# A change to a kernel

A Trainium2 kernel in raw Bass. Each change is traced through the code before it is run; then its result is given, and at the end why.

## The inputs

The reference program's inputs, by name, type and shape:

~~~text
x: float32 [6250, 256]
src: int32 [200000]
dst: int32 [200000]
L0_gnn_W1: float32 [256, 512]
L0_gnn_a_src1: float32 [4, 128]
L0_gnn_a_dst1: float32 [4, 128]
L0_gnn_b1: float32 [512]
L0_gnn_prelu_w: float32 []
L0_gnn_W2: float32 [512, 256]
L0_gnn_a_src2: float32 [1, 256]
L0_gnn_a_dst2: float32 [1, 256]
L0_gnn_b2: float32 [256]
L0_mix_wq: float32 [256, 256]
L0_mix_wk: float32 [256, 256]
L0_mix_wv: float32 [256, 256]
L0_mix_wo: float32 [256, 256]
L0_mix_bo: float32 [256]
L0_mix_ln_k_g: float32 [64]
L0_mix_ln_k_b: float32 [64]
L0_mix_ln_v_g: float32 [64]
L0_mix_ln_v_b: float32 [64]
L0_ffn_Wg: float32 [256, 8]
L0_ffn_bg: float32 [8]
L0_ffn_W1: float32 [8, 256, 1024]
L0_ffn_b1: float32 [8, 1024]
L0_ffn_W2: float32 [8, 1024, 256]
L0_ffn_b2: float32 [8, 256]
~~~

## The kernel

This version passes the check below. Parts that the changes do not touch are left out, as marked.

~~~python
from contextlib import ExitStack
import concourse.bass as bass
from concourse import mybir
ALU = mybir.AluOpType
ACT = mybir.ActivationFunctionType
F32 = mybir.dt.float32
I32 = mybir.dt.int32
BF16 = mybir.dt.bfloat16
AX_X = mybir.AxisListType.X
P = 128
N = 6250
D = 256
DK = D // P
NT = -(-N // P)
NP = NT * P
LAST = N - (NT - 1) * P
U = 7
TRIPS = NT // U
UPARTS = ((0, 4), (4, U))
assert TRIPS * U == NT
EDGES = 200000
TPS = 2
# ... lines 23 to 26 left out
HEADS1 = 4
F1 = 512
MIX_HEADS = 8
HD = 64
EPS = 1e-5
SLOPE = 0.2
# ... lines 33 to 37 left out
SP = SJ * P
CS = 10
# ... lines 40 to 42 left out
GROUP = 4
CGROUPS = CT // GROUP
BLOCK_ROW = 2 * TPS * P + 2
HALF_ROW = 264
ROW1 = 2 * HALF_ROW
ROW2 = HALF_ROW
# ... lines 49 to 53 left out
NEXP = 8
# ... lines 55 to 57 left out
class Memory:
    program = None
    def __init__(self, nc, ctx, stage):
        self.nc, self.ctx, self.stage = nc, ctx, stage
        self.sems = []
        self.starts = []
        Memory.program = Memory.program or ctx
    def sb(self, name, shape, dt=F32):
        return self.ctx.enter_context(self.nc.sbuf_tensor(f"{self.stage}_{name}", shape, dt))
    def ps(self, name, shape, dt=F32):
        return self.ctx.enter_context(self.nc.psum_tensor(f"{self.stage}_{name}", shape, dt))
    def swdge_sem(self, name):
        self.sems.append(self.program.enter_context(self.nc.semaphore(f"{self.stage}_{name}")))
        return self.sems[-1]
    def sem(self, name, starts=0):
        self.sems.append(self.ctx.enter_context(self.nc.semaphore(f"{self.stage}_{name}")))
        self.starts.append((self.sems[-1], starts))
        return self.sems[-1]
    def clear_semaphores(self):
        with self.nc.Block() as block:
            @block.sync
            def _(sp):
                for sem in self.sems:
                    sp.sem_clear(sem)
                for sem, starts in self.starts:
                    if starts:
                        sp.sem_inc(sem, starts)
def after(engine, sem, n):
    engine.wait_ge(sem, n + 1)
def part_of(j):
    return 0 if j < UPARTS[0][1] else 1
def spread(ap, axis, n):
    shape = list(ap.shape)
    return ap.unsqueeze(axis).to_broadcast(shape[:axis] + [n] + shape[axis:])
def by_head(ap, heads, f):
    parts = ap.shape[-1] // HALF_ROW
    of = ap.rearrange("p (a c) -> p a c", a=parts)[:, :, 0:heads * (f + 1)]
    return of.rearrange("p a (h f) -> p a h f", h=heads)
def constants(nc, k):
    with nc.sbuf_tensor("node_i", [P, NT], I32) as node_i, nc.sbuf_tensor("count_i", [P, P], I32) as count_i, nc.Block() as block:
        @block.gpsimd
        def _(pool):
            nc.gpsimd.memset(k["ident"][:, :], 0.0)
            nc.gpsimd.memset(k["ones"][:, :], 1.0)
            nc.gpsimd.memset(k["zeros"][:, :], 0.0)
            nc.gpsimd.iota(node_i[:, :], [[P, NT]], base=0, channel_multiplier=1)
            nc.gpsimd.iota(count_i[:, :], [[1, P]], base=0, channel_multiplier=0)
            pool.drain()
            nc.gpsimd.affine_select(out=k["ident"][:, :], in_=k["ident"][:, :], compare_op=ALU.not_equal, fill=1.0,
                                    base=0, pattern=[[-1, P]], channel_multiplier=1)
            nc.gpsimd.tensor_copy(k["node"][:, :], node_i[:, :])
            nc.gpsimd.tensor_copy(k["count"][:, :], count_i[:, :])
def first_pass(nc, k, d):
    with ExitStack() as ctx:
# ... lines 112 to 114 left out
        avec = m.sb("avec", [P, 2 * HEADS1, P])
        aprod = m.sb("aprod", [P, HEADS1, P])
# ... lines 117 to 125 left out
        h_out = m.sb("h_out", [P, U, ROW1])
# ... lines 127 to 160 left out
        pH = m.ps("pH", [P, 2, F1])
# ... lines 162 to 168 left out
        XPARTS = [(c, min(c + XP, NT)) for c in range(0, NT, XP)]
# ... lines 170 to 172 left out
        weights_in = m.sem("weights_in")
        weights_ready = m.sem("weights_ready")
        stats_done = m.sem("stats_done")
        root_done = m.sem("root_done")
        normed = m.sem("normed")
        turned = m.sem("turned")
        turned_out = m.sem("turned_out")
        multiplied = m.sem("multiplied")
        h_copied = m.sem("h_copied")
        a_copied = m.sem("a_copied")
        row_ready = m.sem("row_ready")
        tails_cleared = m.sem("tails_cleared")
# ... lines 185 to 205 left out
        with nc.Block() as block:
# ... lines 207 to 236 left out
                        sp.dma_start(d["h1"].rearrange("(t p) c -> p t c", p=P)[:, tiles, :], h_out[:, lo:hi, :]).then_inc(stored[s], 16)
# ... lines 238 to 243 left out
            def _(pool):
                nc.gpsimd.iota(window_i[:, :], [[1, NW]], base=1, channel_multiplier=0)
                pool.drain()
                nc.gpsimd.tensor_copy(window[:, :], window_i[:, :])
                pool.drain()
                pool.sem_inc(window_ready, 1)
                pool.wait_ge(run_row_ready, 1)
                pool.indirect_dma_start(run_i[:, :], None, d["dst"].rearrange("(r c) -> r c", c=C),
                                        bass.IndirectOffsetOnAxis(ap=row_i[:, 0:1], axis=0)).then_inc(run_in, 16)
                pool.wait_ge(walk_ready, 1)
                for j in range(SJ):
                    pool.indirect_dma_start(edges[:, j, :], None, d["edges"],
                                            bass.IndirectOffsetOnAxis(ap=etile_i[:, j:j + 1], axis=0)).then_inc(edges_in, 16)
# ... lines 257 to 286 left out
            def _(dve):
# ... lines 288 to 308 left out
                def attention_weights():
                    dve.wait_ge(weights_in, 16 * WLOADS)
                    for kk in range(DK):
                        for s in range(2):
                            nc.vector.tensor_tensor(aprod[:, :, :], w1[:, kk, :].rearrange("p (h f) -> p h f", f=P),
                                                    avec[:, s * HEADS1:(s + 1) * HEADS1, :], ALU.mult)
                            dve.drain()
                            nc.vector.tensor_reduce(wa[:, kk, s * HEADS1:(s + 1) * HEADS1], aprod[:, :, :], AX_X, ALU.add)
                            dve.drain()
                    dve.sem_inc(weights_ready, 1)
# ... lines 319 to 354 left out
                    nc.vector.tensor_scalar(diag[:, :], k["ident"][:, 0:NW], rowend[:, 0:1], None, ALU.mult).then_inc(ends_ready, 1)
# ... lines 356 to 404 left out
                def copy_table(q):
# ... lines 406 to 408 left out
                    to = (meta[:, 0, steps, :], meta[:, 1, steps, :], index[:, steps, :])[n]
# ... lines 410 to 434 left out
                    nc.vector.tensor_copy(k["attn1"][:, t, :], pA[:, t % 2, 0:2 * HEADS1]).then_inc(a_copied, 1)
# ... lines 436 to 440 left out
            def _(pe):
                def turn(t):
                    pe.wait_ge(normed, t + 1)
                    for kk in range(DK):
                        last = nc.tensor.transpose(pT[:, t % 2, kk * P:(kk + 1) * P], xn[:, t % U, kk * P:(kk + 1) * P],
                                                   k["ident"][:, :])
                    last.then_inc(turned, 1)
# ... lines 448 to 453 left out
                        nc.tensor.transpose(turned_w, at_window[:, :], k["ident"][:, :]).then_inc(windows_turned, 1)
# ... lines 455 to 487 left out
def walk_pass(nc, k, d, layer, H, A, F, attn, acc, table):
    HP = H // A
    FH = F // H
    OUT = HP * (FH + 2)
    WIDE = OUT + HP
    RS = 2 if H > 1 else 3
# ... lines 494 to 496 left out
    HA = H - 1 if H > 1 else H
    RK = H * (CT + 1)
    SPREAD = 3 * 2 * H
    AHEAD = RS * CS
# ... lines 501 to 504 left out
    with ExitStack() as ctx:
# ... lines 506 to 512 left out
        goal = m.sb("goal", [P, CS, 3, 2 * H], BF16)
# ... lines 514 to 532 left out
        if mixing:
# ... lines 534 to 558 left out
            pS = m.ps("pS", [P, 2, P])
# ... lines 560 to 585 left out
        peak = pC[:, 196:196 + RK]
# ... lines 587 to 594 left out
        rows_in = [m.swdge_sem(f"rows_in{r}") for r in range(RS)]
# ... lines 596 to 610 left out
        weights_ready = m.sem("weights_ready")
# ... lines 612 to 615 left out
        multiplied = m.sem("multiplied", starts=AHEAD)
# ... lines 617 to 647 left out
        with nc.Block() as block:
            @block.sync
            def _(sp):
# ... lines 651 to 658 left out
                def load_goals(n, i, r):
                    sp.wait_ge(tables_in[r % IS], tables_of(i, r))
                    sp.sem_inc(part_seen, 1)
                    at = windows_of(mybir.EngineType.SP, r)
                    for s in range(CS):
                        sp.dma_start(goal[:, s, :, :], target[:, at[s], :, :]).then_inc(goals_in, 16)
                def load_resets(n, r):
                    of = d["resets"].rearrange("s u w e -> (s u) (w e)")
# ... lines 667 to 674 left out
                def mix_loads():
# ... lines 676 to 681 left out
                    for s in range(2):
                        rows = slice(s * HD, (s + 1) * HD)
# ... lines 684 to 738 left out
            def _(pool):
                def gather(c, i, r):
                    pool.wait_ge(index_in[r % TS], index_of(i, r))
                    for s in range(CS):
                        pool.wait_ge(multiplied, c * CS + s + 1)
                        pool.sem_inc(index_seen, 1)
                        for t in range(s * TPS, (s + 1) * TPS):
                            pool.indirect_dma_start(ring[:, r % RS, t, :], None, table,
                                                    bass.IndirectOffsetOnAxis(ap=index[:, r % TS, t:t + 1], axis=0)).then_inc(rows_in[r % RS], 16)
                loop(gather)(pool)
            @block.scalar
            def _(act):
# ... lines 751 to 760 left out
                def scale(c, i, r, s):
                    act.wait_ge(weights_ready, c + 1)
                    for t in range(s * TPS, (s + 1) * TPS):
                        for h in range(HA):
                            at = h // HP * HALF_ROW + h % HP * (FH + 1)
# ... lines 766 to 786 left out
            def _(pe):
# ... lines 788 to 801 left out
                    nc.tensor.transpose(terms_t, best[:, :, :].rearrange("p h t -> p (h t)"), k["ident"][:, :]).then_inc(best_turned, 1)
# ... lines 803 to 805 left out
                    nc.tensor.matmul(ends_ahead, ahead_max[:, P - 1:P], k["ident"][0:RK, 0:RK], start=True, stop=True)
                    nc.tensor.matmul(ends_back, back_max[:, 0:1], k["ident"][0:RK, 0:RK], start=True, stop=True).then_inc(ends_out, 1)
# ... lines 808 to 873 left out
                    nc.tensor.transpose(peak, full_max[:, :], k["ident"][0:RK, 0:RK]).then_inc(peaks_turned, 1)
                def multiply(c, i, r, s):
# ... lines 876 to 915 left out
            def _(dve):
# ... lines 917 to 947 left out
                def normalise(t):
                    dve.wait_ge(rooted, t + 1)
                    nc.vector.reciprocal(srec[:, :], sroot[:, :])
                    dve.drain()
                    if t >= 1:
                        dve.wait_ge(sums_taken, t)
                    nc.vector.tensor_tensor(kvn[:, :].rearrange("p (h e) -> p h e", e=HD), pKV[:, :].rearrange("p (h e) -> p h e", e=HD),
                                            spread(srec[:, :], 2, HD), ALU.mult).then_inc(kv_normed, 1)
                def mean_of_outer():
# ... lines 957 to 959 left out
                        nc.vector.tensor_tensor(diag[:, :], pR[:, D + q * P:D + (q + 1) * P], k["ident"][:, :], ALU.mult)
# ... lines 961 to 971 left out
                    for q in range(2):
                        for s in range(2):
                            rows = slice(s * HD, (s + 1) * HD)
# ... lines 975 to 1013 left out
                def terms(n, i, r):
# ... lines 1015 to 1018 left out
                    own = terms_of(r).rearrange("p (t a) h -> p a h t", a=A)
# ... lines 1020 to 1067 left out
                def ratios(n, i, r):
# ... lines 1069 to 1071 left out
                    if HA < H:
                        at = HA // HP * HALF_ROW + HA % HP * (FH + 1) + FH
                        nc.vector.tensor_copy(weight_k, ring[:, r % RS, :, at])
                        dve.drain()
                def scale(c, i, r, g):
                    if HA < H:
                        at = HA // HP * HALF_ROW + HA % HP * (FH + 1)
                        rows = ring[:, r % RS, g * GROUP:(g + 1) * GROUP, at:at + FH]
                        nc.vector.tensor_tensor(rows, rows, spread(weight_k[:, g * GROUP:(g + 1) * GROUP], 2, FH), ALU.mult).then_inc(dve_scaled, 1)
                def add(c, i, r, s, w):
# ... lines 1082 to 1084 left out
                    to = acc[:, w, :, :]
# ... lines 1086 to 1096 left out
                def chunk(c, i, r):
# ... lines 1098 to 1101 left out
                    at = windows_of(mybir.EngineType.DVE, r)
# ... lines 1103 to 1136 left out
                    if n:
                        ratios(*n)
                        hits(*n, 0)
                        scale(*n, 0)
                    add(c, i, r, 8, at[8])
                    add(c, i, r, 9, at[9])
# ... lines 1143 to 1150 left out
                gaps(0, 0, 0)
                hits(0, 0, 0, 0)
                ratios(0, 0, 0)
# ... lines 1154 to 1206 stand in the diff
    with ExitStack() as ctx:
# ... lines 1208 to 1348 stand in the diff
        PICKS = 4
        base = m.sb("base", [P, 3, U, D])
        rows = m.sb("rows", [P, 3, U, ROW2])
# ... lines 1352 to 1360 left out
        wg = m.sb("wg", [P, DK, NEXP])
        bg = m.sb("bg", [P, NEXP])
# ... lines 1363 to 1370 left out
        valid = m.sb("valid", [P, NT])
        tri = m.sb("tri", [P, P])
        before = m.sb("before", [P, NT, NEXP])
        total = m.sb("total", [P, NT, NEXP])
# ... lines 1375 to 1387 left out
        empty = m.sb("empty", [P, TT])
        pT = m.ps("pT", [P, 2, 512])
        pG = m.ps("pG", [P, 2, 512])
# ... lines 1391 to 1396 stand in the diff
        self_weighed = m.sem("self_weighed")
        self_added = m.sem("self_added")
        x1_ready = m.sem("x1_ready")
# ... lines 1400 to 1415 left out
        gate_ready = m.sem("gate_ready")
        gate_stored = m.sem("gate_stored")
        m.clear_semaphores()
# ... lines 1419 to 1427 stand in the diff
                        sp.wait_ge(self_added, (g - 2) * U)
                        sp.wait_ge(y_ready, (g - 2) * U)
                        sp.wait_ge(x1_stored[g % 3], 16 * (g // 3))
                    sp.dma_start(base[:, g % 3, :, :], d["base"].rearrange("(t p) c -> p t c", p=P)[:, tiles, :]).then_inc(base_in[g % 3], 16)
                    sp.dma_start(rows[:, g % 3, :, :], d["h2"].rearrange("(t p) c -> p t c", p=P)[:, tiles, :]).then_inc(base_in[g % 3], 16)
                def store_x1(g):
                    sp.wait_ge(x1_ready, (g + 1) * U)
                    if g < TRIPS - 1:
# ... lines 1436 to 1439 left out
                                     base[:, g % 3, 0:U - 1, :]).then_inc(x1_stored[g % 3], 16)
                        sp.dma_start(d["out"][(NT - 1) * P:N, :], base[0:LAST, g % 3, U - 1, :]).then_inc(x1_stored[g % 3], 16)
                def store_y(g):
# ... lines 1443 to 1448 stand in the diff
                    if g >= 1:
                        store_y(g - 1)
                    if g + 2 < TRIPS:
                        load_rows(g + 2)
                store_y(TRIPS - 1)
                sp.wait_ge(gate_ready, 1)
                sp.dma_start(d["y"].rearrange("(t p) c -> p t c", p=P)[:, :, D:], gate[:, :, :]).then_inc(gate_stored, 16)
                for q in range(3):
                    sp.wait_ge(x1_stored[q], 16 * (len(range(q, TRIPS, 3)) + (q == (TRIPS - 1) % 3)))
                for q in range(2):
                    sp.wait_ge(y_stored[q], 16 * len(range(q, TRIPS, 2)))
                sp.wait_ge(gate_stored, 16)
            @block.gpsimd
            def _(pool):
                nc.gpsimd.memset(tri[:, :], 1.0)
                pool.drain()
                nc.gpsimd.affine_select(out=tri[:, :], in_=tri[:, :], compare_op=ALU.is_gt, fill=0.0,
                                        base=0, pattern=[[1, P]], channel_multiplier=-1)
                pool.drain()
                pool.sem_inc(tri_ready, 1)
                for t in range(NT):
                    g, j = t // U, t % U
                    pool.wait_ge(self_weighed, t + 1)
                    nc.gpsimd.tensor_tensor(base[:, g % 3, j, :], rows[:, g % 3, j, 0:D], base[:, g % 3, j, :], ALU.add).then_inc(self_added, 1)
            @block.scalar
            def _(act):
                def root(g):
                    tiles = slice(g * U, (g + 1) * U)
                    act.wait_ge(stats_done, g + 1)
                    nc.scalar.activation(half[:, tiles], var[:, tiles], ACT.Sqrt, bias=eps[:, 0:1]).then_inc(root_done, 1)
                def norm(t):
# ... lines 1480 to 1485 left out
                    nc.scalar.activation(y[:, g % 2, j, :], base[:, g % 3, j, :], ACT.Identity, bias=shift[:, t:t + 1],
                                         scale=rstd[:, t:t + 1]).then_inc(y_ready, 1)
                def copy_turned(t):
# ... lines 1489 to 1491 left out
                    nc.scalar.copy(yT[:, t % 2, :, :].rearrange("p k n -> p (k n)"), pT[:, t % 2, 0:D]).then_inc(yT_ready, 1)
                def weigh(t):
                    g, j = t // U, t % U
# ... lines 1495 to 1500 stand in the diff
                for g in range(TRIPS):
                    norm(g * U)
                    norm(g * U + 1)
                    for j in range(U):
                        copy_turned(g * U + j)
                        if j + 2 < U:
                            norm(g * U + j + 2)
                        if g + 2 < TRIPS:
                            weigh((g + 2) * U + j)
                        if j == 2 and g + 1 < TRIPS:
                            root(g + 1)
                act.wait_ge(gap_ready, 1)
                nc.scalar.activation(best[:, :], best[:, :], ACT.Exp).then_inc(gap_done, 1)
            @block.tensor
            def _(pe):
                pe.wait_ge(loads_in, 48)
                def turn(t):
                    g, j = t // U, t % U
                    pe.wait_ge(y_ready, t + 1)
                    if t >= 2:
                        pe.wait_ge(yT_ready, t - 1)
                    for kk in range(DK):
                        last = nc.tensor.transpose(pT[:, t % 2, kk * P:(kk + 1) * P], y[:, g % 2, j, kk * P:(kk + 1) * P], k["ident"][:, :])
                    last.then_inc(y_turned, 1)
# ... lines 1525 to 1547 left out
            def _(dve):
                nc.vector.memset(eps[:, :], EPS)
                nc.vector.memset(ones_row[:, :], 1.0)
                def residual(g):
# ... lines 1552 to 1554 left out
                        nc.vector.scalar_tensor_tensor(out=base[:, g % 3, j, :], in0=acc[:, t, 0, 0:D], scalar=k["rdenom"][:, t, 0:1],
                                                       in1=base[:, g % 3, j, :], op0=ALU.mult, op1=ALU.add).then_inc(x1_ready, 1)
# ... lines 1557 to 1562 left out
                    nc.vector.tensor_tensor(half[:, tiles], stats[:, tiles, 1], stats[:, tiles, 4], ALU.subtract)
# ... lines 1564 to 1574 left out
                    nc.vector.scalar_tensor_tensor(out=shift[:, tiles], in0=mean[:, tiles], scalar=-0.5, in1=rstd[:, tiles],
                                                   op0=ALU.mult, op1=ALU.mult).then_inc(scale_ready, 1)
                def keep_logits(g):
# ... lines 1578 to 1583 stand in the diff
                for g in range(1, TRIPS):
                    residual(g)
# ... lines 1586 to 1588 left out
                keep_logits(TRIPS - 2)
                keep_logits(TRIPS - 1)
# ... lines 1591 to 1593 left out
                for s, to in enumerate((first, second)):
                    nc.vector.tensor_reduce(top[:, s, :], logits[:, :, :], AX_X, ALU.max)
                    dve.drain()
                    nc.vector.tensor_tensor(code[:, :, :], logits[:, :, :], spread(top[:, s, :], 2, NEXP), ALU.is_equal)
                    dve.drain()
                    nc.vector.tensor_tensor(code[:, :, :], code[:, :, :], spread(rank8[:, :], 1, NT), ALU.mult)
# ... lines 1600 to 1608 left out
                nc.vector.tensor_tensor(best[:, :], top[:, 1, :], top[:, 0, :], ALU.subtract).then_inc(gap_ready, 1)
                nc.vector.tensor_tensor(work[:, :, :], first[:, :, :], second[:, :, :], ALU.add)
                dve.drain()
                nc.vector.tensor_tensor(work[:, :, :], work[:, :, :], spread(valid[:, :], 2, NEXP), ALU.mult).then_inc(chosen, 1)
# ... lines 1613 to 1698 left out
def expert_pass(nc, k, d):
    HC = HID // P
    SX = 6
    SZ = 2
    with ExitStack() as ctx:
        m = Memory(nc, ctx, "expert")
        w1 = m.sb("w1", [P, NEXP, DK, HID])
        w2 = m.sb("w2", [P, NEXP, HC, D])
        b1 = m.sb("b1", [P, NEXP, HC])
        b2 = m.sb("b2", [P, NEXP, D])
        xin = m.sb("xin", [P, SX, YROW])
        total = m.sb("total", [P, SZ, D])
# ... lines 1711 to 1715 left out
        pH = m.ps("pH", [P, 2, 512])
        pG = m.ps("pG", [P, HC, P])
        pO = m.ps("pO", [P, 2, 512])
        bias_in = m.sem("bias_in")
        weights_in = [m.sem(f"weights_in{e}") for e in range(NEXP)]
        experts_in = m.sem("experts_in")
        x_in = [m.swdge_sem(f"x_in{j}") for j in range(SX)]
        x_turned = m.sem("x_turned")
# ... lines 1724 to 1733 left out
        m.clear_semaphores()
        with nc.Block() as block:
            @block.sync
            def _(sp):
# ... lines 1738 to 1744 stand in the diff
                    sp.dma_start(w1[:, e, :, :], d["fw1"][e].rearrange("(k p) h -> p k h", p=P)).then_inc(weights_in[e], 16)
                    sp.dma_start(w2[:, e, :, :], d["fw2"][e].rearrange("(c p) o -> p c o", p=P)).then_inc(weights_in[e], 16)
                    if e == 0:
                        sp.dma_start(b2[:, :, :], d["fb2"].partition_broadcast(P)).then_inc(bias_in, 16)
                        sp.wait_ge(weights_in[e], 32)
                        sp.sem_inc(experts_in, 1)
                sp.wait_ge(weights_in[NEXP - 1], 32)
                sp.sem_inc(experts_in, 1)
            @block.gpsimd
            def _(pool):
                def gather_tokens(t):
                    if t >= SX:
                        pool.wait_ge(x_turned, t - SX + 1)
                        pool.wait_ge(total_ready, t - SX + 1)
                    pool.indirect_dma_start(xin[:, t % SX, :], None, d["y"],
                                            bass.IndirectOffsetOnAxis(ap=k["token_in"][:, t:t + 1], axis=0)).then_inc(x_in[t % SX], 16)
                def gather_totals(t):
                    if t >= 1:
                        pool.wait_ge(total_stored[(t - 1) % SZ], 16 * ((t - 1) // SZ + 1))
                    pool.indirect_dma_start(total[:, t % SZ, :], None, d["out"],
                                            bass.IndirectOffsetOnAxis(ap=k["token_in"][:, t:t + 1], axis=0)).then_inc(total_in[t % SZ], 16)
                def scatter_totals(t):
                    pool.wait_ge(total_ready, t + 1)
                    pool.indirect_dma_start(d["out"], bass.IndirectOffsetOnAxis(ap=k["token_out"][:, t:t + 1], axis=0),
                                            total[:, t % SZ, :], None, bounds_check=N - 1, oob_is_err=False).then_inc(total_stored[t % SZ], 16)
# ... lines 1770 to 1779 left out
            def _(act):
                act.wait_ge(bias_in, 32)
                for t in range(TT):
                    e = act.value_load(k["expert"][0:1, t:t + 1], min_val=0, max_val=NEXP - 1)
                    act.wait_ge(pre_turned, t + 1)
                    if t >= 1:
                        act.wait_ge(down_done, t)
                    for c in range(HC):
                        nc.scalar.activation(hT[:, c, :], pG[:, c, :], ACT.Gelu, bias=b1[:, e, c:c + 1]).then_inc(h_ready, 1)
            @block.vector
            def _(dve):
                dve.wait_ge(bias_in, 32)
                def copy_tokens(t):
                    dve.wait_ge(x_turned, t + 1)
# ... lines 1794 to 1825 left out
            def _(pe):
# ... lines 1827 to 1831 left out
                        last = nc.tensor.transpose(pX[:, kk * P:(kk + 1) * P], xin[:, t % SX, kk * P:(kk + 1) * P], k["ident"][:, :])
# ... lines 1833 to 1845 left out
                def turn(t):
                    pe.wait_ge(pre_ready, t + 1)
                    for c in range(HC):
                        last = nc.tensor.transpose(pG[:, c, :], pre[:, c * P:(c + 1) * P], k["ident"][:, :])
                    last.then_inc(pre_turned, 1)
# ... lines 1851 to 1870 left out
def build_program(nc, d, until=99):
    with ExitStack() as ctx:
        Memory.program = ctx
        m = Memory(nc, ctx, "all")
        k = dict(
            ident=m.sb("ident", [P, P]), ones=m.sb("ones", [P, P]), zeros=m.sb("zeros", [P, 1]),
            node=m.sb("node", [P, NT]), count=m.sb("count", [P, P]),
            attn1=m.sb("attn1", [P, NT, 2 * HEADS1]), attn2=m.sb("attn2", [P, NT, 2]))
        def scratch(name, shape, dt=F32):
            return nc.dram_tensor(f"s_{name}", shape, dt, kind="Internal").ap()
        d["h1"] = scratch("h1", [NP, ROW1])
        d["h2"] = scratch("h2", [NP, ROW2])
# ... lines 1883 to 1892 left out
        first_pass(nc, k, d)
        with nc.sbuf_tensor("acc1", [P, NT, 2, 2 * P + 4], F32) as acc:
# ... lines 1895 to 1908 stand in the diff
    import numpy as np
    g = {n: np.asarray(v) for n, v in inputs.items()}
    dst, src = g["dst"].astype(np.int32, copy=False), g["src"].astype(np.int32, copy=False)
# ... lines 1912 to 1914 left out
    block = TPS * P
    edges = np.concatenate([dst_ext[0:EP:block, None], dst_ext[1:EP + 1].reshape(BLOCKS, block),
                            dst_ext[block + 1::block, None], src_pad.reshape(BLOCKS, block)], axis=1)
    valid = np.ones((P, NT), np.float32)
    valid[LAST:, NT - 1] = 0.0
    c = np.ascontiguousarray
    return {
        "x": np.concatenate([g["x"], np.zeros((NP - N, D), np.float32)]),
        "dst": c(dst_ext[1:EP + 1]), "edges": c(edges), "valid": valid,
# ... lines 1924 to 1944 left out
~~~

## The check

Each version is built for the chip and then run in the instruction-level simulator with its race detector on. The run must end, and the outputs must be finite and agree with the reference within bounds. A version can fail by a data race, a semaphore race, a deadlock, NaN or inf, wrong values, a read of memory that it has not written, or a refusal by the build. The simulator fills memory that was never written with NaN and refuses most reads of bytes that still belong to an earlier tile.

## Change 1, to the kernel above

~~~diff
--- before.py
+++ after.py
@@ -1154,53 +1154,48 @@
                 scale(0, 0, 0, 0)
                 dve.wait_ge(acc_cleared, 1)
                 loop(chunk)(dve)
-def self_weights(nc, k, layer, H, A, F, attn, acc):
-    with ExitStack() as ctx:
-        m = Memory(nc, ctx, f"share{layer}")
-        total = m.sb("total", [P, NT, H])
-        peak = m.sb("peak", [P, NT, H])
-        some = m.sb("some", [P, NT, H])
-        logit = m.sb("logit", [P, NT, H])
-        own = m.sb("own", [P, NT, H])
-        logit_ready = m.sem("logit_ready")
-        own_ready = m.sem("own_ready")
-        m.clear_semaphores()
-        with nc.Block() as block:
-            @block.vector
-            def _(dve):
-                def leaky(ap):
-                    nc.vector.scalar_tensor_tensor(out=ap, in0=ap, scalar=SLOPE, in1=ap, op0=ALU.mult, op1=ALU.max)
-                source, goal = attn[:, :, 0:H], attn[:, :, H:2 * H]
-                HP, FH = H // A, F // H
-                for h in range(H):
-                    at = h % HP * (FH + 1) + FH
-                    nc.vector.tensor_copy(total[:, :, h], acc[:, :, h // HP, at])
-                    nc.vector.tensor_copy(peak[:, :, h], acc[:, :, h // HP, HP * (FH + 1) + h % HP])
-                dve.drain()
-                nc.vector.tensor_scalar(some[:, :, :], total[:, :, :], 0.0, None, ALU.is_gt)
-                nc.vector.tensor_tensor(peak[:, :, :], peak[:, :, :], source, ALU.subtract)
-                nc.vector.tensor_tensor(logit[:, :, :], source, goal, ALU.add)
-                dve.drain()
-                nc.vector.tensor_tensor(peak[:, :, :], peak[:, :, :], some[:, :, :], ALU.mult)
-                leaky(logit[:, :, :])
-                dve.drain()
-                nc.vector.tensor_tensor(peak[:, :, :], peak[:, :, :], source, ALU.add)
-                dve.drain()
-                nc.vector.tensor_tensor(peak[:, :, :], peak[:, :, :], goal, ALU.add)
-                dve.drain()
-                leaky(peak[:, :, :])
-                dve.drain()
-                nc.vector.tensor_tensor(logit[:, :, :], logit[:, :, :], peak[:, :, :], ALU.subtract).then_inc(logit_ready, 1)
-                dve.wait_ge(own_ready, 1)
-                nc.vector.tensor_tensor(total[:, :, :], total[:, :, :], own[:, :, :], ALU.add)
-                dve.drain()
-                nc.vector.reciprocal(k["rdenom"][:, :, 0:H], total[:, :, :])
-                dve.drain()
-                nc.vector.tensor_tensor(k["self_share"][:, :, 0:H], own[:, :, :], k["rdenom"][:, :, 0:H], ALU.mult)
-            @block.scalar
-            def _(act):
-                act.wait_ge(logit_ready, 1)
-                nc.scalar.activation(own[:, :, :], logit[:, :, :], ACT.Exp).then_inc(own_ready, 1)
+class SelfWeights:
+    def __init__(self, m, H):
+        self.total, self.peak, self.some, self.logit, self.own = (
+            m.sb(f"share_{n}", [P, NT, H]) for n in ("total", "peak", "some", "logit", "own"))
+        self.logit_ready = m.sem("logit_ready")
+        self.own_ready = m.sem("own_ready")
+        self.share_ready = m.sem("share_ready")
+    def on_vector(self, nc, dve, k, H, A, F, attn, acc):
+        total, peak, some, logit, own = self.total, self.peak, self.some, self.logit, self.own
+        def leaky(ap):
+            nc.vector.scalar_tensor_tensor(out=ap, in0=ap, scalar=SLOPE, in1=ap, op0=ALU.mult, op1=ALU.max)
+        source, goal = attn[:, :, 0:H], attn[:, :, H:2 * H]
+        HP, FH = H // A, F // H
+        for h in range(H):
+            at = h % HP * (FH + 1) + FH
+            nc.vector.tensor_copy(total[:, :, h], acc[:, :, h // HP, at])
+            nc.vector.tensor_copy(peak[:, :, h], acc[:, :, h // HP, HP * (FH + 1) + h % HP])
+        dve.drain()
+        nc.vector.tensor_scalar(some[:, :, :], total[:, :, :], 0.0, None, ALU.is_gt)
+        nc.vector.tensor_tensor(peak[:, :, :], peak[:, :, :], source, ALU.subtract)
+        nc.vector.tensor_tensor(logit[:, :, :], source, goal, ALU.add)
+        dve.drain()
+        nc.vector.tensor_tensor(peak[:, :, :], peak[:, :, :], some[:, :, :], ALU.mult)
+        leaky(logit[:, :, :])
+        dve.drain()
+        nc.vector.tensor_tensor(peak[:, :, :], peak[:, :, :], source, ALU.add)
+        dve.drain()
+        nc.vector.tensor_tensor(peak[:, :, :], peak[:, :, :], goal, ALU.add)
+        dve.drain()
+        leaky(peak[:, :, :])
+        dve.drain()
+        nc.vector.tensor_tensor(logit[:, :, :], logit[:, :, :], peak[:, :, :], ALU.subtract).then_inc(self.logit_ready, 1)
+        dve.wait_ge(self.own_ready, 1)
+        nc.vector.tensor_tensor(total[:, :, :], total[:, :, :], own[:, :, :], ALU.add)
+        dve.drain()
+        nc.vector.reciprocal(k["rdenom"][:, :, 0:H], total[:, :, :])
+        dve.drain()
+        nc.vector.tensor_tensor(k["self_share"][:, :, 0:H], own[:, :, :], k["rdenom"][:, :, 0:H], ALU.mult).then_inc(self.share_ready, 1)
+        dve.drain()
+    def on_scalar(self, nc, act):
+        act.wait_ge(self.logit_ready, 1)
+        nc.scalar.activation(self.own[:, :, :], self.logit[:, :, :], ACT.Exp).then_inc(self.own_ready, 1)
 def finish_layer1(nc, k, d, acc):
     NB = F1 // P
     HP = HEADS1 // 2
@@ -1208,141 +1203,164 @@
         m = Memory(nc, ctx, "finish1")
         w2 = m.sb("w2", [P, NB, D + 2])
         avec = m.sb("avec", [P, 2, D])
-        aprod = m.sb("aprod", [P, NB, D])
+        aprod = m.sb("aprod", [P, 2, NB, D])
         bias = m.sb("bias", [P, F1])
         slope = m.sb("slope", [P, 1])
-        rows = m.sb("rows", [P, U, ROW1])
+        rows = m.sb("rows", [P, 2, U, ROW1])
         own = m.sb("own", [P, 2, NB, P])
         norm = m.sb("norm", [P, 2, NB, P])
         pos = m.sb("pos", [P, 2, NB, P])
         neg = m.sb("neg", [P, 2, NB, P])
         z = m.sb("z", [P, 2, NB, P])
-        h_out = m.sb("h_out", [P, U, ROW2])
+        h_out = m.sb("h_out", [P, 2, U, ROW2])
         pS = m.ps("pS", [P, 2, 512])
         pH = m.ps("pH", [P, 2, 512])
+        share = SelfWeights(m, HEADS1)
         weights_in = m.sem("weights_in")
         weights_ready = m.sem("weights_ready")
-        rows_in = [m.sem("rows_in0"), m.sem("rows_in1")]
-        normed = m.sem("normed", starts=1)
-        turned = m.sem("turned", starts=1)
-        pos_ready = m.sem("pos_ready", starts=1)
-        z_ready = m.sem("z_ready", starts=1)
-        multiplied = m.sem("multiplied", starts=1)
-        h_copied = m.sem("h_copied", starts=1)
-        h_stored = [m.sem("h_stored0"), m.sem("h_stored1")]
-        h_free = [m.sem("h_free0", starts=1), m.sem("h_free1", starts=1)]
+        bias_in = m.sem("bias_in")
+        slope_ready = m.sem("slope_ready")
+        tails_cleared = m.sem("tails_cleared")
+        rows_in = [[m.sem(f"rows_in{b}{s}") for s in range(2)] for b in range(2)]
+        own_weighed = m.sem("own_weighed")
+        own_added = m.sem("own_added")
+        normed = m.sem("normed")
+        turned = m.sem("turned")
+        parts_ready = m.sem("parts_ready")
+        z_ready = m.sem("z_ready")
+        multiplied = m.sem("multiplied")
+        h_copied = m.sem("h_copied")
+        h_stored = [[m.sem(f"h_stored{b}{s}") for s in range(2)] for b in range(2)]
         m.clear_semaphores()
         with nc.Block() as block:
             @block.sync
             def _(sp):
-                loads = [(w2[:, :, 0:D], d["w2"].rearrange("(b p) c -> p b c", p=P)), (avec[:, 0:1, :], d["a_src2"].partition_broadcast(P)),
-                         (avec[:, 1:2, :], d["a_dst2"].partition_broadcast(P)), (slope[:, :], d["prelu_w"].partition_broadcast(P)),
-                         (bias[:, :], d["b1"].partition_broadcast(P))]
-                for to, of in loads:
+                def load_rows(g):
+                    for s, (lo, hi) in enumerate(UPARTS):
+                        if g >= 2:
+                            sp.wait_ge(own_weighed, (g - 2) * U + hi)
+                        sp.dma_start(rows[:, g % 2, lo:hi, :], d["h1"].rearrange("(t p) c -> p t c", p=P)[:, g * U + lo:g * U + hi, :]
+                                     ).then_inc(rows_in[g % 2][s], 16)
+                for to, of in ((bias[:, :], d["b1"].partition_broadcast(P)), (slope[:, :], d["prelu_w"].partition_broadcast(P))):
+                    sp.dma_start(to, of).then_inc(bias_in, 16)
+                load_rows(0)
+                for to, of in ((w2[:, :, 0:D], d["w2"].rearrange("(b p) c -> p b c", p=P)), (avec[:, 0:1, :], d["a_src2"].partition_broadcast(P)),
+                               (avec[:, 1:2, :], d["a_dst2"].partition_broadcast(P))):
                     sp.dma_start(to, of).then_inc(weights_in, 16)
-                def load_rows(i, s):
-                    lo, hi = UPARTS[s]
-                    sp.dma_start(rows[:, lo:hi, :], d["h1"].rearrange("(t p) c -> p t c", p=P)[:, bass.ds(i * U + lo, hi - lo), :]
-                                 ).then_inc(rows_in[s], 16)
-                load_rows(0, 0)
-                load_rows(0, 1)
-                def trip(i, more):
+                load_rows(1)
+                for g in range(TRIPS):
                     for s, (lo, hi) in enumerate(UPARTS):
-                        after(sp, h_copied, i * U + hi)
-                        sp.dma_start(d["h2"].rearrange("(t p) c -> p t c", p=P)[:, bass.ds(i * U + lo, hi - lo), :],
-                                     h_out[:, lo:hi, :]).then_inc(h_stored[s], 16)
-                        if more:
-                            load_rows(i + 1, s)
-                        sp.wait_ge(h_stored[s], 16 * (i + 1))
-                        sp.sem_inc(h_free[s], 1)
-                with sp.Fori(0, TRIPS - 1) as i:
-                    trip(i, True)
-                trip(TRIPS - 1, False)
+                        sp.wait_ge(h_copied, g * U + hi)
+                        sp.dma_start(d["h2"].rearrange("(t p) c -> p t c", p=P)[:, g * U + lo:g * U + hi, :],
+                                     h_out[:, g % 2, lo:hi, :]).then_inc(h_stored[g % 2][s], 16)
+                    if g + 2 < TRIPS:
+                        load_rows(g + 2)
+                for b in range(2):
+                    for s in range(2):
+                        sp.wait_ge(h_stored[b][s], 16 * len(range(b, TRIPS, 2)))
+            @block.gpsimd
+            def _(pool):
+                for t in range(NT):
+                    pool.wait_ge(own_weighed, t + 1)
+                    nc.gpsimd.tensor_tensor(own[:, t % 2, :, :].rearrange("p h f -> p (h f)"), own[:, t % 2, :, :].rearrange("p h f -> p (h f)"),
+                                            bias[:, :], ALU.add).then_inc(own_added, 1)
             @block.vector
             def _(dve):
-                nc.vector.memset(h_out[:, :, D + 1:], 0.0)
-                dve.wait_ge(weights_in, 16 * 5)
-                for s in range(2):
-                    nc.vector.tensor_tensor(aprod[:, :, :], w2[:, :, 0:D], spread(avec[:, s, :], 1, NB), ALU.mult)
-                    dve.drain()
-                    nc.vector.tensor_reduce(w2[:, :, D + s], aprod[:, :, :], AX_X, ALU.add)
-                    dve.drain()
-                nc.vector.tensor_scalar(slope[:, :], slope[:, :], -1.0, None, ALU.mult)
-                dve.drain()
-                dve.sem_inc(weights_ready, 1)
-                def add_own(i, t, j):
-                    dve.wait_ge(rows_in[part_of(j)], 16 * (i + 1))
+                def prelu(t):
+                    dve.wait_ge(parts_ready, t + 1)
+                    if t >= 2:
+                        dve.wait_ge(multiplied, t - 1)
+                    nc.vector.scalar_tensor_tensor(out=z[:, t % 2, :, :], in0=neg[:, t % 2, :, :], scalar=slope[:, 0:1],
+                                                   in1=pos[:, t % 2, :, :], op0=ALU.mult, op1=ALU.add).then_inc(z_ready, 1)
+                def normalise(t):
+                    if t >= 2:
+                        dve.wait_ge(turned, t - 1)
+                    dve.wait_ge(own_added, t + 1)
+                    for h in range(HEADS1):
+                        at = h % HP * (P + 1)
+                        last = nc.vector.scalar_tensor_tensor(out=norm[:, t % 2, h, :], in0=acc[:, t, h // HP, at:at + P],
+                                                              scalar=k["rdenom"][:, t, h:h + 1], in1=own[:, t % 2, h, :],
+                                                              op0=ALU.mult, op1=ALU.add)
+                    last.then_inc(normed, 1)
+                def attention_weights():
+                    dve.wait_ge(weights_in, 16 * 3)
+                    for s in range(2):
+                        nc.vector.tensor_tensor(aprod[:, s, :, :], w2[:, :, 0:D], spread(avec[:, s, :], 1, NB), ALU.mult)
+                    dve.drain()
+                    for s in range(2):
+                        nc.vector.tensor_reduce(w2[:, :, D + s], aprod[:, s, :, :], AX_X, ALU.add)
+                    dve.drain()
+                    dve.sem_inc(weights_ready, 1)
+                nc.vector.memset(h_out[:, :, :, D + 1:], 0.0).then_inc(tails_cleared, 1)
+                dve.wait_ge(bias_in, 32)
+                nc.vector.tensor_scalar(slope[:, :], slope[:, :], -1.0, None, ALU.mult).then_inc(slope_ready, 1)
+                share.on_vector(nc, dve, k, HEADS1, 2, F1, k["attn1"], acc)
+                normalise(0)
+                attention_weights()
+                for t in range(1, NT):
+                    normalise(t)
+                    prelu(t - 1)
+                prelu(NT - 1)
+            @block.scalar
+            def _(act):
+                share.on_scalar(nc, act)
+                act.wait_ge(slope_ready, 1)
+                act.wait_ge(tails_cleared, 1)
+                def weigh_own(t):
+                    g, j = t // U, t % U
+                    if j in (0, UPARTS[0][1]):
+                        act.wait_ge(rows_in[g % 2][part_of(j)], 16 * (g // 2 + 1))
+                    if t >= 2:
+                        act.wait_ge(normed, t - 1)
                     for h in range(HEADS1):
                         at = h // HP * HALF_ROW + h % HP * (P + 1)
-                        nc.vector.scalar_tensor_tensor(out=own[:, j % 2, h, :], in0=rows[:, j, at:at + P], scalar=k["self_share"][:, bass.ds(t, 1), h],
-                                                       in1=bias[:, h * P:(h + 1) * P], op0=ALU.mult, op1=ALU.add)
-                def normalise(i, t, j):
-                    b = j % 2
-                    after(dve, turned, i * U + max(j - 1, 0))
-                    for h in range(HEADS1):
-                        at = h % HP * (P + 1)
-                        last = nc.vector.scalar_tensor_tensor(out=norm[:, b, h, :], in0=acc[:, t, h // HP, at:at + P],
-                                                              scalar=k["rdenom"][:, bass.ds(t, 1), h], in1=own[:, b, h, :],
-                                                              op0=ALU.mult, op1=ALU.add)
-                    last.then_inc(normed, 1)
-                def prelu(i, t, j):
-                    after(dve, pos_ready, t + 1)
-                    after(dve, multiplied, i * U + max(j - 1, 0))
-                    nc.vector.scalar_tensor_tensor(out=z[:, j % 2, :, :], in0=neg[:, j % 2, :, :], scalar=slope[:, 0:1],
-                                                   in1=pos[:, j % 2, :, :], op0=ALU.mult, op1=ALU.add).then_inc(z_ready, 1)
-                with dve.Fori(0, TRIPS) as i:
-                    for j in range(U):
-                        t = i * U + j
-                        if j == 0:
-                            add_own(i, t, 0)
-                        dve.drain()
-                        normalise(i, t, j)
-                        if j + 1 < U:
-                            add_own(i, t + 1, j + 1)
-                        if j:
-                            prelu(i, t - 1, j - 1)
-                    prelu(i, i * U + U - 1, U - 1)
-            @block.scalar
-            def _(act):
-                act.wait_ge(weights_ready, 1)
-                def parts(i, t, j):
-                    after(act, turned, t + 1)
-                    after(act, z_ready, i * U + max(j - 1, 0))
-                    of = pS[:, j % 2, :].rearrange("p (b n) -> p b n", n=P)
-                    nc.scalar.activation(pos[:, j % 2, :, :], of, ACT.Relu)
-                    nc.scalar.activation(neg[:, j % 2, :, :], of, ACT.Relu, scale=-1.0).then_inc(pos_ready, 1)
-                def copy_out(i, t, j):
-                    after(act, multiplied, t + 1)
-                    act.wait_ge(h_free[part_of(j)], i + 1)
-                    nc.scalar.copy(k["attn2"][:, t, :], pH[:, j % 2, D:D + 2])
-                    nc.scalar.copy(h_out[:, j, 0:D + 1], pH[:, j % 2, 0:D + 1]).then_inc(h_copied, 1)
-                with act.Fori(0, TRIPS) as i:
-                    for j in range(U):
-                        parts(i, i * U + j, j)
-                        if j:
-                            copy_out(i, i * U + j - 1, j - 1)
-                    copy_out(i, i * U + U - 1, U - 1)
+                        last = nc.scalar.activation(own[:, t % 2, h, :], rows[:, g % 2, j, at:at + P], ACT.Copy, scale=k["self_share"][:, t, h:h + 1])
+                    last.then_inc(own_weighed, 1)
+                def parts(t):
+                    act.wait_ge(turned, t + 1)
+                    if t >= 2:
+                        act.wait_ge(z_ready, t - 1)
+                    nc.scalar.activation(pos[:, t % 2, :, :].rearrange("p b n -> p (b n)"), pS[:, t % 2, :], ACT.Relu)
+                    nc.scalar.activation(neg[:, t % 2, :, :].rearrange("p b n -> p (b n)"), pS[:, t % 2, :], ACT.Relu, scale=-1.0).then_inc(parts_ready, 1)
+                def copy_out(t):
+                    g, j = t // U, t % U
+                    act.wait_ge(multiplied, t + 1)
+                    if g >= 2 and j in (0, UPARTS[0][1]):
+                        act.wait_ge(h_stored[g % 2][part_of(j)], 16 * (g // 2))
+                    nc.scalar.copy(k["attn2"][:, t, :], pH[:, t % 2, D:D + 2])
+                    nc.scalar.copy(h_out[:, g % 2, j, 0:D + 1], pH[:, t % 2, 0:D + 1]).then_inc(h_copied, 1)
+                act.wait_ge(share.share_ready, 1)
+                weigh_own(0)
+                weigh_own(1)
+                for t in range(NT):
+                    parts(t)
+                    if t + 2 < NT:
+                        weigh_own(t + 2)
+                    if t >= 1:
+                        copy_out(t - 1)
+                copy_out(NT - 1)
             @block.tensor
             def _(pe):
+                def turn(t):
+                    pe.wait_ge(normed, t + 1)
+                    if t >= 2:
+                        pe.wait_ge(parts_ready, t - 1)
+                    for b in range(NB):
+                        last = nc.tensor.transpose(pS[:, t % 2, b * P:(b + 1) * P], norm[:, t % 2, b, :], k["ident"][:, :])
+                    last.then_inc(turned, 1)
+                def multiply(t):
+                    pe.wait_ge(z_ready, t + 1)
+                    if t >= 2:
+                        pe.wait_ge(h_copied, t - 1)
+                    for b in range(NB):
+                        last = nc.tensor.matmul(pH[:, t % 2, 0:D + 2], z[:, t % 2, b, :], w2[:, b, :], start=(b == 0), stop=(b == NB - 1))
+                    last.then_inc(multiplied, 1)
+                turn(0)
                 pe.wait_ge(weights_ready, 1)
-                def turn(i, t, j):
-                    after(pe, normed, t + 1)
-                    after(pe, pos_ready, i * U + max(j - 1, 0))
-                    for b in range(NB):
-                        last = nc.tensor.transpose(pS[:, j % 2, b * P:(b + 1) * P], norm[:, j % 2, b, :], k["ident"][:, :])
-                    last.then_inc(turned, 1)
-                def multiply(i, t, j):
-                    after(pe, z_ready, t + 1)
-                    after(pe, h_copied, i * U + max(j - 1, 0))
-                    for b in range(NB):
-                        last = nc.tensor.matmul(pH[:, j % 2, 0:D + 2], z[:, j % 2, b, :], w2[:, b, :], start=(b == 0), stop=(b == NB - 1))
-                    last.then_inc(multiplied, 1)
-                with pe.Fori(0, TRIPS) as i:
-                    for j in range(U):
-                        turn(i, i * U + j, j)
-                        if j:
-                            multiply(i, i * U + j - 1, j - 1)
-                    multiply(i, i * U + U - 1, U - 1)
+                for t in range(NT):
+                    if t + 1 < NT:
+                        turn(t + 1)
+                    multiply(t)
 def finish_layer2(nc, k, d, acc):
     with ExitStack() as ctx:
         m = Memory(nc, ctx, "finish2")
@@ -1391,6 +1409,7 @@
         pB = m.ps("pB", [P, 512])
         pC = m.ps("pC", [P, 512])
         pI = m.ps("pI", [P, 512])
+        share = SelfWeights(m, 1)
         loads_in = m.sem("loads_in")
         tri_ready = m.sem("tri_ready")
         base_in = [m.sem(f"base_in{q}") for q in range(3)]
@@ -1419,9 +1438,6 @@
         with nc.Block() as block:
             @block.sync
             def _(sp):
-                sp.dma_start(wg[:, :, :], d["wg"].rearrange("(k p) e -> p k e", p=P)).then_inc(loads_in, 16)
-                sp.dma_start(bg[:, :], d["bg"].partition_broadcast(P)).then_inc(loads_in, 16)
-                sp.dma_start(valid[:, :], d["valid"]).then_inc(loads_in, 16)
                 def load_rows(g):
                     tiles = slice(g * U, (g + 1) * U)
                     if g >= 3:
@@ -1443,6 +1459,9 @@
                     sp.wait_ge(y_ready, (g + 1) * U)
                     sp.dma_start(d["y"].rearrange("(t p) c -> p t c", p=P)[:, g * U:(g + 1) * U, 0:D], y[:, g % 2, :, :]).then_inc(y_stored[g % 2], 16)
                 load_rows(0)
+                sp.dma_start(wg[:, :, :], d["wg"].rearrange("(k p) e -> p k e", p=P)).then_inc(loads_in, 16)
+                sp.dma_start(bg[:, :], d["bg"].partition_broadcast(P)).then_inc(loads_in, 16)
+                sp.dma_start(valid[:, :], d["valid"]).then_inc(loads_in, 16)
                 load_rows(1)
                 for g in range(TRIPS):
                     store_x1(g)
@@ -1495,6 +1514,8 @@
                     act.wait_ge(base_in[g % 3], 32 * (g // 3 + 1))
                     row = rows[:, g % 3, j, 0:D]
                     nc.scalar.activation(row, row, ACT.Copy, scale=k["self_share"][:, t, 0:1]).then_inc(self_weighed, 1)
+                share.on_scalar(nc, act)
+                act.wait_ge(share.share_ready, 1)
                 for t in range(2 * U):
                     weigh(t)
                 root(0)
@@ -1578,6 +1599,7 @@
                     dve.wait_ge(gated, (g + 1) * U)
                     nc.vector.tensor_tensor(logits[:, g * U:(g + 1) * U, :], pG[:, g % 2, 0:U * NEXP].rearrange("p (t e) -> p t e", e=NEXP),
                                             spread(bg[:, :], 1, U), ALU.add).then_inc(logits_ready, 1)
+                share.on_vector(nc, dve, k, 1, 1, D, k["attn2"], acc)
                 residual(0)
                 scales(0)
                 dve.wait_ge(loads_in, 48)
@@ -1738,7 +1760,7 @@
                 sp.dma_start(b1[:, :, :], d["fb1_t"]).then_inc(bias_in, 16)
                 for e in range(NEXP):
                     if e == 1:
-                        sp.wait_ge(x_turned, 2)
+                        sp.wait_ge(x_turned, 1)
                     if e >= 2:
                         sp.wait_ge(weights_in[e - 1], 32)
                         sp.sem_inc(experts_in, 1)
@@ -1895,14 +1917,12 @@
             walk_pass(nc, k, d, 1, HEADS1, 2, F1, k["attn1"], acc, d["h1"])
             with nc.sbuf_tensor("self_share1", [P, NT, HEADS1], F32) as share, nc.sbuf_tensor("rdenom1", [P, NT, HEADS1], F32) as rdenom:
                 k.update(self_share=share, rdenom=rdenom)
-                self_weights(nc, k, 1, HEADS1, 2, F1, k["attn1"], acc)
                 finish_layer1(nc, k, d, acc)
         k.update(self_share=m.sb("self_share2", [P, NT, 1]), rdenom=m.sb("rdenom2", [P, NT, 1]),
                  token_in=m.sb("token_in", [P, TT], I32), token_out=m.sb("token_out", [P, TT], I32),
                  mix_weight=m.sb("mix_weight", [P, 2, NT]), expert=m.sb("expert", [1, TT], I32))
         with nc.sbuf_tensor("acc2", [P, NT, 1, D + 2], F32) as acc:
             walk_pass(nc, k, d, 2, 1, 1, D, k["attn2"], acc, d["h2"])
-            self_weights(nc, k, 2, 1, 1, D, k["attn2"], acc)
             finish_layer2(nc, k, d, acc)
         expert_pass(nc, k, d)
 def lay_out(inputs):
~~~

### Trace

1. Hunks in order.
 - (a) `self_weights` becomes class `SelfWeights`: five `share_*` buffers [P, NT, H], semaphores `logit_ready`, `own_ready`, new `share_ready`.
 - (b) `finish_layer1`: `aprod`, `rows`, `h_out` doubled; Fori loops unrolled; row weighing moved to Scalar, bias add to GpSimd; semaphores renamed and restarted from 0.
 - (c) `finish_layer2`: creates `share`, moves the `wg`, `bg`, `valid` loads after `load_rows(0)`, and calls `on_scalar` and `on_vector`.
 - (d) `expert_pass`: `x_turned` wait 2 becomes 1.
 - (e) `build_program`: both `self_weights` calls removed.

2. Space for (b), NT = 49, bytes per partition. `w2` 4128, `avec` 2048, `aprod` 8192, `bias` 2048, `slope` 4, `rows` 2·7·528·4 = 29568, five [2,4,128] buffers 20480, `h_out` 14784, share buffers 5·784 = 3920: 85172. `acc1` adds 101920, share and rdenom 1568, printed constants 3696. The sum is 192356. The Trainium skill gives about 208 KiB = 212992 usable, so some 20 KB remain. PSUM is unchanged: `pS` and `pH` take two banks each. Layer 2 grows by 980 bytes only.

3. Are the share semaphores cleared before use? `share = SelfWeights(m, HEADS1)` stands before `m.clear_semaphores()` in both passes and goes through `m.sem`. The buffer names carry `share_`, so `finish1_share_own` does not meet `finish1_own`. Other names in finish2 are partly left out; no printed one matches.

4. Share chain. Vector's last subtract increments `logit_ready`; Scalar waits 1, writes `own`, increments `own_ready`; Vector waits 1 before reading `own`. `rdenom` is followed by a drain before `self_share` reads it, and another drain ends `on_vector`, so `normalise(0)` reads settled `rdenom`. Scalar reads `self_share` only after `act.wait_ge(share.share_ready, 1)`, which is the increment of the instruction that wrote it. Closed.

5. Who orders `bias` for GpSimd, which has no `bias_in` wait? Vector runs `dve.wait_ge(bias_in, 32)`, the sum of both loads, before `on_vector`; that leads to `share_ready`; Scalar waits for it before `weigh_own`; GpSimd waits `own_weighed, t + 1`. The chain carries the load to the add. The operands are all fp32 SBUF of shape [P, 512], which GpSimd may access.

6. `slope` is negated in place after `bias_in` 32; the drains in `on_vector` lie before `prelu` reads it. Closed.

7. The `own` slots. `weigh_own(2)` overwrites slot 0 after `normed` ≥ 1, so after `normalise(0)`, which itself waited `own_added` ≥ 1. At t = 24: `normed` ≥ 23 means normalise(22) has finished. Four activations write, and the last increments `own_weighed`; the skill describes Scalar as strict FIFO. GpSimd's add at t waits for t + 1 and touches one slot; the next add touches the other, so the skill's warning on cores running apart between Pool instructions is not met. Vector waits the add's own completion increment.

8. Is `Copy` with a [P,1] scale legal on Scalar? ScalarE takes scale as a per-partition pointer operand by the skill, and `k["self_share"][:, t, h:h + 1]` is [P,1]. Legal.

9. `rows`. `load_rows(2)` part 0 waits `own_weighed` ≥ 4, part 1 ≥ 7; g = 6 waits 32 and 35. These are the trip g−2 readers. `weigh_own` waits `16 * (g // 2 + 1)` at j = 0 and 4: 16 for g = 0 and 1, 32 for g = 2, 64 for g = 6. Could two loads on one semaphore be in flight together? The load of g + 2 follows an `own_weighed` count that itself followed the complete load of g, so no.

10. `h_out`. `copy_out(14)` waits `h_stored[0][0]` ≥ 16; j = 4 waits `[0][1]` ≥ 16. At g = 6 both need 48, the stores of 0, 2 and 4. The store of g + 2 follows a copy that waited for the store of g, so increments do not mix. The final waits are 64 for b = 0 and 48 for b = 1, matching 4 and 3 stores. The tails: `tails_cleared` follows the memset, Scalar waits it before any copy, and SP stores after `h_copied`. Columns 0 to 256 come from the copy, 257 to 263 from the memset; no unwritten byte is stored.

11. PSUM and the remaining double buffers.
 - `pS`: turn(t) waits `parts_ready` ≥ t − 1, incremented by the second of two reads of parts(t−2); parts(t) waits `turned` ≥ t + 1. One bank per parity, so PE and Scalar never share a bank unordered.
 - `pH`: multiply(t) waits `h_copied` ≥ t − 1, copy_out(t) waits `multiplied` ≥ t + 1.
 - `norm`: normalise(t) waits `turned` ≥ t − 1.
 - `pos`, `neg`: parts(t) waits `z_ready` ≥ t − 1.
 - `z`: prelu(t) waits `multiplied` ≥ t − 1.
 Every one leaves the t − 2 user finished.

12. Attention columns. Both products go to separate `aprod` halves, then a drain, two reduces into `w2` columns 256 and 257, a drain, and `weights_ready`. PE waits it after `turn(0)`, which does not touch `w2`. `weights_in` is 48 for three loads. Closed.

13. Deadlock, by hand. Scalar weighs 0 and 1 without `normed`. GpSimd adds; Vector normalise(0); PE turn(0). Scalar parts(0), weigh_own(2) with `normed` 1. Vector finishes attention weights, then normalise(1) with `own_added` 2, prelu(0) with `parts_ready` 1. PE turn(1), multiply(0) with `z_ready` 1. Scalar parts(1), weigh_own(3), copy_out(0). Middle, t = 20: normalise(20) needs weigh_own(20), issued in Scalar's trip 18; prelu(19) needs parts(19); copy_out(19) needs multiply(19), behind turn(20), behind normalise(20). All earlier. Last: Scalar's parts(48) needs turn(48), issued in PE's t = 47; multiply(48) needs prelu(48), Vector's last; copy_out(48) waits 49. It ends.

14. Does SP hold Scalar? `load_rows(g + 2)` is issued after copy_out(7g + 6); weigh_own(7g + 14) runs in Scalar's t = 7g + 12, after copy_out(7g + 10). No cycle.

15. Hunk (c). H = 1, A = 1: `at` = 256 and peak at 257 fit the 258-wide `acc`. Scalar's `on_scalar` and `share_ready` wait come before `weigh`, Vector's `on_vector` before `residual(0)`, so neither side waits on a later instruction. `rdenom` has a drain ahead of `residual`. All three `loads_in` loads still reach 48, and PE and Vector wait for 48; SP does not block between them.

16. Hunk (d). The count 1 is reached before 2, and each expert owns its `w1` and `w2` slots, so the earlier load overwrites nothing. The PE lines that increment `x_turned` are partly left out; a lower threshold on the same counter cannot create a cycle.

17. Hunk (e). The removed Block also separated walk from finish; the Block of `clear_semaphores` still stands between. The walk's closing waits are left out, so no claim rests on them.

18. No fault was found. The riskiest new access is GpSimd's in-place add on `own` with an unwaited `bias`; it closes by `dve.wait_ge(bias_in, 32)` ahead of `share_ready`, and the slot reuse by `act.wait_ge(normed, t - 1)`. The forecast is a pass; residual doubt lies in the unprinted finish2 and walk lines.

Verdict before the run: it passes the check (chance of passing: 90 in 100).

### Result

The version passed the check. It also gave the right result on a Trainium2 chip.

## Why change 1 passed

A near version failed with a semaphore race:

~~~text
SemaphoreRace: Activation (I-49737) waits for semaphore $181 finish1_rows_in0 >= 16, which can be met by SP (I-49238) (incremented it to 16) and also by SP (I-49243) (incremented it to 32): on hardware the wait may pass after either.
~~~

From that version to this one (the hunks that bear on the fault; 5 others are left out):

~~~diff
--- before.py
+++ after.py
@@ -1218,14 +1220,16 @@
         weights_ready = m.sem("weights_ready")
         bias_in = m.sem("bias_in")
+        slope_ready = m.sem("slope_ready")
         tails_cleared = m.sem("tails_cleared")
-        rows_in = [m.sem("rows_in0"), m.sem("rows_in1")]
+        rows_in = [[m.sem(f"rows_in{b}{s}") for s in range(2)] for b in range(2)]
         own_weighed = m.sem("own_weighed")
         own_added = m.sem("own_added")
         normed = m.sem("normed")
         turned = m.sem("turned")
+        parts_ready = m.sem("parts_ready")
         z_ready = m.sem("z_ready")
         multiplied = m.sem("multiplied")
         h_copied = m.sem("h_copied")
-        h_stored = [m.sem("h_stored0"), m.sem("h_stored1")]
+        h_stored = [[m.sem(f"h_stored{b}{s}") for s in range(2)] for b in range(2)]
         m.clear_semaphores()
         with nc.Block() as block:
@@ -1237,5 +1241,5 @@
                             sp.wait_ge(own_weighed, (g - 2) * U + hi)
                         sp.dma_start(rows[:, g % 2, lo:hi, :], d["h1"].rearrange("(t p) c -> p t c", p=P)[:, g * U + lo:g * U + hi, :]
-                                     ).then_inc(rows_in[s], 16)
+                                     ).then_inc(rows_in[g % 2][s], 16)
                 for to, of in ((bias[:, :], d["b1"].partition_broadcast(P)), (slope[:, :], d["prelu_w"].partition_broadcast(P))):
                     sp.dma_start(to, of).then_inc(bias_in, 16)
@@ -1249,9 +1253,10 @@
                         sp.wait_ge(h_copied, g * U + hi)
                         sp.dma_start(d["h2"].rearrange("(t p) c -> p t c", p=P)[:, g * U + lo:g * U + hi, :],
-                                     h_out[:, g % 2, lo:hi, :]).then_inc(h_stored[s], 16)
+                                     h_out[:, g % 2, lo:hi, :]).then_inc(h_stored[g % 2][s], 16)
                     if g + 2 < TRIPS:
                         load_rows(g + 2)
-                for s in range(2):
-                    sp.wait_ge(h_stored[s], 16 * TRIPS)
+                for b in range(2):
+                    for s in range(2):
+                        sp.wait_ge(h_stored[b][s], 16 * len(range(b, TRIPS, 2)))
             @block.gpsimd
             def _(pool):
@@ -1282,19 +1293,22 @@
                     dve.sem_inc(weights_ready, 1)
                 nc.vector.memset(h_out[:, :, :, D + 1:], 0.0).then_inc(tails_cleared, 1)
+                dve.wait_ge(bias_in, 32)
+                nc.vector.tensor_scalar(slope[:, :], slope[:, :], -1.0, None, ALU.mult).then_inc(slope_ready, 1)
                 share.on_vector(nc, dve, k, HEADS1, 2, F1, k["attn1"], acc)
-                dve.wait_ge(bias_in, 32)
                 normalise(0)
                 attention_weights()
                 for t in range(1, NT):
                     normalise(t)
+                    prelu(t - 1)
+                prelu(NT - 1)
             @block.scalar
             def _(act):
                 share.on_scalar(nc, act)
-                act.wait_ge(bias_in, 32)
+                act.wait_ge(slope_ready, 1)
                 act.wait_ge(tails_cleared, 1)
                 def weigh_own(t):
                     g, j = t // U, t % U
                     if j in (0, UPARTS[0][1]):
-                        act.wait_ge(rows_in[part_of(j)], 16 * (g + 1))
+                        act.wait_ge(rows_in[g % 2][part_of(j)], 16 * (g // 2 + 1))
                     if t >= 2:
                         act.wait_ge(normed, t - 1)
@@ -1303,15 +1317,15 @@
                         last = nc.scalar.activation(own[:, t % 2, h, :], rows[:, g % 2, j, at:at + P], ACT.Copy, scale=k["self_share"][:, t, h:h + 1])
                     last.then_inc(own_weighed, 1)
-                def prelu(t):
+                def parts(t):
                     act.wait_ge(turned, t + 1)
                     if t >= 2:
-                        act.wait_ge(multiplied, t - 1)
-                    nc.scalar.activation(z[:, t % 2, :, :].rearrange("p b n -> p (b n)"), pS[:, t % 2, :], ACT.Prelu,
-                                         alpha=slope[:, 0:1]).then_inc(z_ready, 1)
+                        act.wait_ge(z_ready, t - 1)
+                    nc.scalar.activation(pos[:, t % 2, :, :].rearrange("p b n -> p (b n)"), pS[:, t % 2, :], ACT.Relu)
+                    nc.scalar.activation(neg[:, t % 2, :, :].rearrange("p b n -> p (b n)"), pS[:, t % 2, :], ACT.Relu, scale=-1.0).then_inc(parts_ready, 1)
                 def copy_out(t):
                     g, j = t // U, t % U
                     act.wait_ge(multiplied, t + 1)
                     if g >= 2 and j in (0, UPARTS[0][1]):
-                        act.wait_ge(h_stored[part_of(j)], 16 * (g - 1))
+                        act.wait_ge(h_stored[g % 2][part_of(j)], 16 * (g // 2))
                     nc.scalar.copy(k["attn2"][:, t, :], pH[:, t % 2, D:D + 2])
                     nc.scalar.copy(h_out[:, g % 2, j, 0:D + 1], pH[:, t % 2, 0:D + 1]).then_inc(h_copied, 1)
~~~

The change loads `h1` rows two trips ahead. `load_rows(0)` and `load_rows(1)` are both issued with no wait, because `sp.wait_ge(own_weighed, (g - 2) * U + hi)` runs only for g of 2 or more.

In the near version both added 16 to `rows_in[s]`. Scalar's `act.wait_ge(rows_in[part_of(j)], 16 * (g + 1))` asked for 16 at trip 0. The message names `finish1_rows_in0 >= 16`, with one SP increment to 16 and another to 32; these are likely the part-0 loads of trips 0 and 1. The rule is in the message and in the Trainium skill's DMA page: two transfers in flight on one semaphore can meet a wait together, before the first has landed.

Here `rows_in[g % 2][s]` gives each slot and part its own semaphore, and the wait is `16 * (g // 2 + 1)`. The next load on one semaphore is trip g + 2; it waits for `own_weighed`, whose increments follow Scalar's wait for trip g. So one load at most is outstanding there.

`h_stored` had the same pattern in the near version (not run past the first message); it is split likewise, and `copy_out` waits `16 * (g // 2)`.

The trace in hindsight. The forecast was right. Step 9 decided it: it asked whether two loads on one semaphore could be in flight and closed that with the `own_weighed` count; step 10 did the same for the stores. Recounted: waits 16, 32 and 64 for g = 0, 2 and 6, stores 64 and 48, and 192356 bytes all hold. Step 18 called the GpSimd read of `bias` riskiest; its chain holds, but the near run broke at the access of step 9. Steps 3, 16 and 17 touched left-out lines. The pass and the chip run settle those doubts for this version: unprinted finish2 names, the `x_turned` increments and the walk's closing waits did no harm.

To carry over. When a change prefetches a second buffer by DMA, check that no wait can be met by the increments of a transfer that it does not count. Find the wait that puts the next transfer on that semaphore after the consumer's wait for the previous one, or after the previous one's completion.
